# A change to a kernel

A Trainium2 kernel in Tile. Each change is traced through the code before it is run; then its result is given, and at the end why.

## The inputs

From the reference program:

~~~python
kernel_name = 'mk_xattn_ffn_d2_seqx_r8_22d154'
~~~

The reference program's inputs, by name, type and shape:

~~~text
x: float32 [32, 56, 256]
ctx_2048: float32 [32, 1500, 256]
mask_BxS2_bk0: bool [32, 1500]
L0_xattn_decay: float32 []
L0_xattn_W_in: float32 [256, 256]
L0_xattn_b_in: float32 [256]
L0_xattn_W_out: float32 [256, 256]
L0_xattn_b_out: float32 [256]
L0_xattn_gamma: float32 [256]
L0_xattn_beta: float32 [256]
L0_ffn_gate_w: float32 [16, 256]
L0_ffn_w_gate: float32 [16, 176, 256]
L0_ffn_w_up: float32 [16, 176, 256]
L0_ffn_w_down: float32 [16, 256, 176]
L1_ffn_gate_w: float32 [2, 256]
L1_ffn_w_gate: float32 [2, 1024, 256]
L1_ffn_w_up: float32 [2, 1024, 256]
L1_ffn_w_down: float32 [2, 256, 1024]
~~~

## The kernel

This version passes the check below. Parts that the changes do not touch are left out, as marked.

~~~python
from contextlib import ExitStack
import concourse.bass as bass
import concourse.tile as tile
from concourse import mybir
from concourse.masks import make_identity
from concourse._compat import with_exitstack
F32 = mybir.dt.float32
U8 = mybir.dt.uint8
BF16 = mybir.dt.bfloat16
I32 = mybir.dt.int32
AF = mybir.ActivationFunctionType
ALU = mybir.AluOpType
AX = mybir.AxisListType
ET = mybir.EngineType
PSUM = bass.MemoryType.PSUM
DRAM = bass.MemoryType.DRAM
P = 128
B, S, D, T = 32, 56, 256, 1500
KD = D // P
NP = B // 2
TOK = 2 * S
NM, JM = 3, 4
NCH = NM * JM
TS = (T - P * JM) // (NM - 1)
TD = P * JM - TS
Q = 32
NE = D // Q
CW = NCH * D
NRING, NXTRA = 5, 4
E0, F0, K0 = 16, 176, 6
# ... lines 31 to 33 left out
H0 = F0 // 2
W0 = 2 * KD * F0 + 2 * D
W1 = 2 * KD * (F1 // NQ1) + 2 * D
NL = B * S // P
NLP = Q // 2
NOT = 4 * P
# ... lines 40 to 45 stand in the diff
BIG = 1e30
GONE = -3e38
JW = 3
WIN = P * JW
LATE = T - WIN
SPAN = 2048
# ... lines 52 to 54 left out
def xattn_ffn_kernel(
    ctx: ExitStack,
    tc: tile.TileContext,
    x: bass.AP,
    cx: bass.AP,
    mask: bass.AP,
    decay: bass.AP,
    w_in: bass.AP,
    b_in: bass.AP,
    w_out: bass.AP,
    b_out: bass.AP,
    gamma: bass.AP,
    beta: bass.AP,
    gw0: bass.AP,
    wg0: bass.AP,
    wu0: bass.AP,
    wd0: bass.AP,
    gw1: bass.AP,
    wg1: bass.AP,
    wu1: bass.AP,
    wd1: bass.AP,
    out: bass.AP,
):
    nc = tc.nc
    V, A, PE, G = nc.vector, nc.scalar, nc.tensor, nc.gpsimd
    const = ctx.enter_context(tc.tile_pool(name="const", bufs=1))
    small = ctx.enter_context(tc.tile_pool(name="small", bufs=4))
    at2 = ctx.enter_context(tc.tile_pool(name="at2", bufs=2))
    dram = ctx.enter_context(tc.tile_pool(name="scratch", bufs=1, space=DRAM))
    ctx.enter_context(tc.manual_schedule(engines={ET.PE, ET.DVE, ET.Activation, ET.SP}))
    xn0 = dram.tile([NP * P, D], F32, name="xn0")
    xr0 = dram.tile([NP * P, D], F32, name="xr0")
    ys0 = dram.tile([NB0 * P, D], F32, name="ys0")
# ... lines 88 to 90 left out
    ident = const.tile([P, P], F32, name="ident")
    make_identity(nc, ident)
    ones = const.tile([P, P], F32, name="ones")
    G.memset(ones, 1.0)
    before = const.tile([P, P], F32, name="before")
    G.memset(before, 1.0)
    G.affine_select(
        out=before, in_=before, compare_op=ALU.is_gt, fill=0.0,
        base=0, pattern=[[1, P]], channel_multiplier=-1,
    )
    eps = const.tile([P, 1], F32, name="eps")
    G.memset(eps, EPS)
    valid = const.tile([P, 1], F32, name="valid")
    V.tensor_reduce(
        valid, ident.rearrange("p (h s) -> p h s", s=64)[:, :, 0:S], AX.XY, ALU.add
    )
    row = const.tile([P, 1], F32, name="row")
    V.tensor_reduce(row, before, AX.X, ALU.add)
    V.tensor_scalar(row, row, -1.0, float(P - 1), ALU.mult, ALU.add)
    lower = const.tile([P, 1], F32, name="lower")
    V.tensor_scalar(lower, row, 64.0, None, ALU.is_ge)
    tok = const.tile([P, 1], F32, name="tok")
    V.scalar_tensor_tensor(tok, lower, -float(64 - S), row, ALU.mult, ALU.add)
    far = const.tile([P, 1], F32, name="far")
    V.tensor_scalar(far, valid, -float(FAR), float(FAR - 1), ALU.mult, ALU.add)
    e16 = const.tile([P, E0], F32, name="e16")
    V.tensor_tensor_scan(e16, ones[:, 0:E0], ones[:, 0:E0], -1.0, ALU.mult, ALU.add)
    ids = const.tile([P, NP], F32, name="ids")
    V.tensor_scalar(ids, e16, float(P), row, ALU.mult, ALU.add)
    i128 = const.tile([1, NB1], F32, name="i128")
# ... lines 121 to 123 left out
    V.tensor_scalar(i128, i128, float(P), None, ALU.mult)
    xr = const.tile([P, NP, D], F32, name="xr")
    G.memset(xr, 0.0)
    gw0_sb = const.tile([P, KD, E0], F32, name="gw0_sb")
    gw1_sb = const.tile([P, KD, E1], F32, name="gw1_sb")
    sel = const.tile([P, NP, E0], F32, name="sel")
    pos = const.tile([P, NP, E0], F32, name="pos")
    lvl = const.tile([P, NP, E0], F32, name="lvl")
    idx = const.tile([P, NB0], I32, name="idx")
    ei = const.tile([1, P], I32, name="ei")
    wgt = const.tile([P, NB0], F32, name="wgt")
    slot = const.tile([P, NL, E0], F32, name="slot")
    early = const.tile([P, NP, K0], I32, name="early")
    terms = const.tile([P, WIN], BF16, name="terms")
    G.memset(terms, 0.0)
    pick = const.tile([P, B], BF16, name="pick")
    V.tensor_copy(pick, ident[:, 0:B])
# ... lines 141 to 146 stand in the diff
        nc.sync.dma_start(
            out=c.rearrange("p (m j) d -> p m (j d)", j=JM),
            in_=bass.AP(cx.tensor, b * T * D, [[JM * D, P], [TS * D, NM], [1, JM * D]]),
        )
    def start_of(b):
        return nc.sync.value_load(starts[0:1, b : b + 1], min_val=0, max_val=LATE)
    def window(p, h):
        j = (2 * p + h) % 4 * JW
        return slots[p // 2 if p < 8 else p // 2 + 1][:, j : j + JW, :]
    def load_window(b):
        nc.sync.dma_start(
            out=window(b // 2, b % 2).rearrange("p j d -> p (j d)"),
            in_=cxf[bass.ds(start_of(b) + b * T, WIN), :].rearrange("(p j) d -> p (j d)", j=JW),
        )
# ... lines 161 to 163 left out
        V.bn_stats(out=st, in_=src)
        V.bn_aggr(out=mv[:, 0:2], in_=st)
        return mv
    def inverse_root(dst, var):
        A.activation(dst, var, AF.Ln, bias=eps)
        A.activation(dst, dst, AF.Exp, scale=-0.5)
    def turned_rows(pool, ps, tag, xn):
        tp = ps.tile([P, 512], F32, tag=tag, name="tp")
        for k in range(KD):
            PE.transpose(tp[:, k * P : (k + 1) * P], xn[:, k * P : (k + 1) * P], ident)
        xT = pool.tile([P, KD, P], F32, tag="xT", name="xT")
        A.copy(xT.rearrange("p k c -> p (k c)"), tp[:, 0 : KD * P])
        return xT
    def loose(group, i):
        tc.declare_no_dep(i.ins, group=group, reason="no two rows have one place")
        tc.add_to_no_dep_group(group, i.ins)
# ... lines 180 to 191 stand in the diff
        for e in range(half):
            for c in range(2):
                r = 0
                while r < H0:
                    f = e * F0 + c * H0 + r
                    n = min(H0 - r, P - f % P)
                    o = 2 * KD * F0 + c * D
                    k = f // P
                    yield lambda r=r, n=n, e=e, o=o, f=f, k=k: nc.sync.dma_start(
                        out=w0_sb[r : r + n, e :: half, o : o + D],
                        in_=wd0[f % P : f % P + n, k :: half * F0 // P, :][:, 0:2, :],
                    )
                    r += n
    with tc.tile_pool(name="p1", bufs=1) as p1, tc.tile_pool(name="p3", bufs=3) as p3, tc.tile_pool(
        name="xn", bufs=4
    ) as xnp, tc.tile_pool(name="z", bufs=4) as zp, tc.tile_pool(name="p1_ps", bufs=5, space=PSUM) as ps, tc.tile_pool(
        name="p1_acc", bufs=2, space=PSUM
    ) as psa, tc.tile_pool(name="p1_own", bufs=1, space=PSUM) as pso, ExitStack() as p1x:
        kd = p1.tile([1, 4], F32, name="kd")
        nc.sync.dma_start(out=kd[:, 0:1], in_=decay)
        xv = x.rearrange("(p h) s d -> h s p d", h=2)
        for i in range(NRING):
            load_ctx(i, slots[i])
# ... lines 215 to 217 left out
                        out=xr[64 * h : 64 * h + S, 4 * i : 4 * i + 4, :],
                        in_=xv[h][:, 4 * i : 4 * i + 4, :],
                    )
        p0 = p1x.enter_context(ExitStack())
        pw0 = p0.enter_context(tc.tile_pool(name="p0", bufs=1))
        win_sb = pw0.tile([P, KD, D], F32, name="win_sb")
        wout_sb = pw0.tile([P, KD, D], F32, name="wout_sb")
        bin_sb = p1.tile([P, KD], F32, name="bin_sb")
        bout_sb = p1.tile([1, D], F32, name="bout_sb")
        gam = p1.tile([P, D], F32, name="gam")
        bet = p1.tile([P, D], F32, name="bet")
        for sb, w in ((win_sb, w_in), (wout_sb, w_out), (bin_sb, b_in), (bout_sb, b_out)):
            nc.gpsimd.dma_start(out=sb, in_=w)
        for sb, w in ((gam, gamma.partition_broadcast(P)), (bet, beta.partition_broadcast(P))):
            nc.gpsimd.dma_start(out=sb, in_=w)
        for sb, w in ((gw0_sb, gw0), (gw1_sb, gw1)):
            nc.gpsimd.dma_start(out=sb, in_=w)
        mrow = w0_sb[0:B, 4, 0 : T // 4].bitcast(U8)
        nc.gpsimd.dma_start(out=mrow, in_=mask)
        V.scalar_tensor_tensor(kd[:, 1:2], kd[:, 0:1], -1.0, kd[:, 0:1], ALU.mult, ALU.min)
        A.activation(kd[:, 1:2], kd[:, 1:2], AF.Exp)
# ... lines 239 to 242 left out
        flip = w0_sb[:, 15, 0:P]
        G.memset(flip, 0.0)
        G.affine_select(
# ... lines 246 to 248 left out
        crow = w0_sb[0:1, 13:15, :].rearrange("o a b -> o (a b)")[:, 0:T]
# ... lines 250 to 253 left out
        ccol = p1.tile([P, NCH], F32, name="ccol")
        cz = p1.tile([P, NCH, Q + 1], F32, name="cz")
        G.memset(cz, 0.0)
        cr = ps.tile([P, 512], F32, tag="ps", name="cr")
        for j in range(NCH):
# ... lines 259 to 264 left out
        V.tensor_copy(ccol, cr[:, 0:NCH])
        cf = ps.tile([P, 512], F32, tag="ps", name="cf")
        PE.matmul(cf[:, 0:NCH], lhsT=flip, rhs=ccol, start=True, stop=True)
        for j in range(NCH):
            V.tensor_copy(cz[:, j, 1:2], cf[:, NCH - 1 - j : NCH - j])
# ... lines 270 to 273 left out
        sel2 = p1.tile([P, Q], F32, name="sel2")
        V.tensor_reduce(sel2, ident.rearrange("p (g b) -> p b g", b=Q), AX.X, ALU.add)
# ... lines 276 to 278 left out
        def count_in(b):
            p, h = divmod(b, 2)
            if h == 0:
                keep(p, acc=psa.tile([P, 512], F32, tag="acc", name="acc"))
            acc = pend[p]["acc"]
            c = slots[b % NRING]
            for m in range(NCH // 4):
                for g in range(4):
                    j = 4 * m + g
                    PE.matmul(
                        acc[Q * g : Q * g + Q, 0:D],
                        lhsT=cz[:, j, 1 - h : 1 - h + Q], rhs=c[:, j, :],
                        start=(h == 0 and m == 0), stop=(h == 1 and m == NCH // 4 - 1),
                    )
            if b + NRING < B:
                load_ctx(b + NRING, c)
        for b in range(2):
            count_in(b)
        wiT = pw0.tile([P, KD, D], F32, name="wiT")
        for e in range(KD):
            wp = ps.tile([P, 512], F32, tag="ps", name="wp")
            for k in range(KD):
                PE.transpose(
                    wp[:, k * P : (k + 1) * P], win_sb[:, k, e * P : (e + 1) * P], ident
                )
            A.copy(wiT[:, e, :], wp[:, 0:D])
        wc = p1.tile([P, KD, D], F32, name="wc")
        for k in range(KD):
            wp = ps.tile([P, 512], F32, tag="ps", name="wp")
# ... lines 308 to 312 left out
            A.copy(wc[:, k, :], wp[:, 0:D])
        cs = p1.tile([P, 2], F32, name="cs")
        V.tensor_reduce(cs[:, 0:1], cz[:, :, 1], AX.X, ALU.add)
        cp = ps.tile([P, 512], F32, tag="ps", name="cp")
        PE.matmul(cp[:, 0:1], lhsT=ones, rhs=cs[:, 0:1], start=True, stop=True)
        V.tensor_copy(cs[:, 1:2], cp[:, 0:1])
        bcol = p1.tile([P, KD], F32, name="bcol")
        V.tensor_scalar(bcol, bin_sb, cs[:, 1:2], 1.0 / T, ALU.mult, ALU.mult)
        vp = ps.tile([P, 512], F32, tag="ps", name="vp")
        for e in range(KD):
            PE.matmul(
                vp[:, 0:D], lhsT=bcol[:, e : e + 1].to_broadcast([P, P]), rhs=wout_sb[:, e, :],
                start=(e == 0), stop=False,
            )
        PE.matmul(vp[:, 0:D], lhsT=ones[0:1, :], rhs=bout_sb, start=False, stop=True)
        cvec = p1.tile([1, D], F32, name="cvec")
        A.copy(cvec, vp[0:1, 0:D])
        sm = p1.tile([3, D], F32, name="sm")
        nc.gpsimd.dma_start(out=sm[2:3], in_=cvec)
        t3 = p1.tile([P, 3], F32, name="t3")
        V.tensor_scalar(t3[:, 0:1], lower, -1.0, 1.0, ALU.mult, ALU.add)
        V.tensor_copy(t3[:, 1:2], lower)
        V.memset(t3[:, 2:3], 1.0)
        takes = p1.tile([3, P], F32, name="takes")
        tk = ps.tile([P, 512], F32, tag="ps", name="tk")
        PE.transpose(tk[0:3, 0:P], t3, ident)
        V.tensor_copy(takes, tk[0:3, 0:P])
        p0.close()
        p2 = p1x.enter_context(tc.tile_pool(name="p2", bufs=1))
# ... lines 342 to 348 stand in the diff
        V.tensor_scalar(i99[:, 0, :], iota[:, 0:NB0], -float(NOT), None, ALU.add)
        om = p2.tile([P, 4], F32, name="om")
        V.tensor_reduce(
            om[:, 1:2], ident.rearrange("p (g o l) -> p g o l", o=2, l=NLP)[:, :, 1, :], AX.XY,
            ALU.add,
# ... lines 354 to 361 left out
        vals = p2.tile([P, NE * P], F32, name="vals")
        vals = vals.rearrange("p (i e o l) -> p i e o l", i=2, e=E0, o=2)
        owned = pso.tile([P, 4, P], F32, name="owned")
        row1 = p2.tile([P, 1], F32, name="row1")
        V.tensor_scalar(row1, row, 1.0, None, ALU.add)
        base0 = p1.tile([P, E0], F32, name="base0")
        V.memset(base0, 0.0)
        zc = {}
        st = p1.tile([P, NP, 6], F32, name="sts")
        mva = p1.tile([P, NP, 2], F32, name="mva")
        rsa = p1.tile([P, NP], F32, name="rsa")
# ... lines 373 to 377 left out
        def first_rows(o):
            for p in range(o, o + 2):
                zc[p] = zp.tile([P, D], F32, tag="z", name="z")
                G.tensor_scalar(
                    zc[p], xr[:, p, :], mva[:, p, 0:1], rsa[:, p : p + 1],
                    ALU.subtract, ALU.mult,
                )
                G.tensor_tensor(xr[:, p, :], xr[:, p, :], bet, ALU.add)
        def sum_out(p):
            acc = p3.tile([P, D], F32, tag="acc", name="acc")
            A.copy(acc, pend[p]["acc"][:, 0:D])
            keep(p, acc=acc)
        def sum_in_columns(p):
            sp = ps.tile([P, 512], F32, tag="ps", name="sp")
            for k in range(KD):
                PE.matmul(
                    sp[:, 2 * k : 2 * k + 2], lhsT=pend[p]["acc"][:, k * P : (k + 1) * P],
# ... lines 395 to 401 left out
        def projected(p):
            sT = ps.tile([P, 512], F32, tag="ps", name="sT")
# ... lines 404 to 408 left out
            A.copy(sm[0:2, :], sT[0:2, 0:D])
        def to_rows(p):
            bp = ps.tile([P, 512], F32, tag="ps", name="bp")
# ... lines 412 to 437 left out
        def turned(p):
            keep(p, xT=turned_rows(p3, ps, "ps", pend[p]["xn"]))
        def gate(p):
            lp = ps.tile([P, 512], F32, tag="ps", name="lp")
            for k in range(KD):
                PE.matmul(
                    lp[:, 0:E0], lhsT=pend[p]["xT"][:, k, :], rhs=gw0_sb[:, k, :],
# ... lines 445 to 447 left out
        def best(p):
            lg = lgs[p % 2]
            A.copy(lg[:, 0:E0], pend[p]["lp"][:, 0:E0])
# ... lines 451 to 454 left out
            V.memset(m8[:, K0:8], -BIG)
# ... lines 456 to 459 left out
            A.activation(pr, lg[:, 0:E0], AF.Exp, bias=nm[:, 0:1], accum_out=nm[:, 1:2])
            keep(p, nm=nm, pr=pr)
        def ranks(p):
            rk = ps.tile([P, 512], F32, tag="ps", name="rk")
# ... lines 464 to 466 left out
        def counted(p):
            rk = pend[p]["rk"]
            V.tensor_tensor(pos[:, p, :], rk[:, 0:E0], base0, ALU.add)
            V.tensor_tensor(base0, base0, rk[:, E0 : 2 * E0], ALU.add)
        def places(p):
            nm, pr = pend[p]["nm"], pend[p]["pr"]
            qi = small.tile([P, E0], I32, tag="qi", name="qi")
# ... lines 474 to 477 left out
            V.scalar_tensor_tensor(
                off, lvl[:, p, :], -float(P), pos[:, p, :], ALU.mult, ALU.add
# ... lines 480 to 482 left out
            V.tensor_tensor(
                v[:, :, 0, :], e16.unsqueeze(1).to_broadcast([P, E0, NLP]),
                lvl[:, p, :].unsqueeze(2).to_broadcast([P, E0, NLP]), ALU.is_equal,
            )
            V.reciprocal(nm[:, 1:2], nm[:, 1:2])
            V.scalar_tensor_tensor(
                v[:, :, 1, :], v[:, :, 0, :], nm[:, 1:2],
                pr.unsqueeze(2).to_broadcast([P, E0, NLP]), ALU.mult, ALU.mult,
            )
            A.activation(v[:, :, 0, :], v[:, :, 0, :], AF.Copy, scale=ids[:, p : p + 1])
            keep(p, off=off)
        def ones_at(p, h):
            off = pend[p]["off"][:, NE * h : NE * h + NE]
            oh = ohp.tile([P, NE, P], F32, tag="oh", name="oh")
            n = NE // 2 if h and p < NP - 1 else NE
            V.tensor_tensor(
                oh[:, 0:n], iota.unsqueeze(1).to_broadcast([P, n, P]),
                off[:, 0:n].unsqueeze(2).to_broadcast([P, n, P]), ALU.is_equal,
            )
# ... lines 502 to 514 stand in the diff
                c, g = divmod(e, 4)
                PE.matmul(
                    owned[Q * g : Q * g + Q, c, :],
                    lhsT=vals[:, p % 2, e].rearrange("p o l -> p (o l)"),
                    rhs=t["hots"][e // NE][:, e % NE, :],
                    start=(p == 0 and c == 0), stop=(p == NP - 1 and c == 3),
                )
        lgs = [p1.tile([P, E0 + 2], F32, name=f"lg{i}") for i in range(2)]
        for lg in lgs:
            G.memset(lg[:, E0 : E0 + 2], -BIG)
        first_stats(0)
        first_rows(0)
        pieces = list(w0_down_pieces())
        at_t = w0_sb[0:B, 0:2, :].rearrange("p a b -> p (a b)")[:, 0:T]
        seen = w0_sb[0:B, 2:4, :].rearrange("p a b -> p (a b)")[:, 0:T]
        ends = w0_sb[0:B, 5, 0:4]
        turns = w0_sb[0:B, 6, 0 : 4 * Q].rearrange("p (i q) -> p i q", q=Q)
        V.memset(turns, 0.0)
        V.tensor_tensor_scan(
            at_t, ones[0:B, 0:1].to_broadcast([B, T]), ones[0:B, 0:1].to_broadcast([B, T]), 0.0,
# ... lines 535 to 540 left out
        V.tensor_scalar(at_t, at_t, -1.0, float(SPAN + 1), ALU.mult, ALU.add)
# ... lines 542 to 545 left out
        V.tensor_scalar(ends[:, 2:3], ends[:, 1:2], -1.0, float(SPAN), ALU.mult, ALU.add)
        V.tensor_scalar(turns[:, 0, 0:1], ends[:, 2:3], float(LATE), None, ALU.min)
        V.tensor_scalar(
            turns[:, 1, 0:1], ends[:, 0:1], turns[:, 0, 0:1], float(WIN), ALU.subtract, ALU.is_gt
# ... lines 550 to 553 left out
        V.tensor_reduce(turns[0:1, 0, 0:1], turns[0:1, 3, :], AX.X, ALU.max)
        V.tensor_copy(bad, turns[0:1, 0, 0:1])
        def some_pieces(n):
            for _ in range(n):
                if pieces:
                    pieces.pop(0)()
        for p in range(NP):
# ... lines 561 to 574 left out
            if p >= 3:
                ones_at(p - 3, 1)
            if p >= 1:
                second_norm(p - 1)
                away(p - 1)
                some_pieces(1)
# ... lines 581 to 586 stand in the diff
                counted(p - 2)
                places(p - 2)
            if p >= 1:
                gate(p - 1)
            to_rows(p)
            if p < 3:
                first_stats(4 * p + 4)
            if p >= 1:
                best(p - 1)
# ... lines 596 to 628 stand in the diff
        V.tensor_tensor_scan(
            slot.rearrange(flat), ones[:, 0:1].to_broadcast([P, NL * E0]), real.rearrange(flat),
            0.0, ALU.mult, ALU.add,
        )
        at_ = vals[:, NP % 2]
        V.scalar_tensor_tensor(
            at_[0:1, :, 0, 0:NL].rearrange("p e l -> p l e"), real[0:1], -float(NOT),
            slot[0:1], ALU.mult, ALU.add,
        )
        A.copy(at_[0:1, :, 1, 0:NL], at_[0:1, :, 0, 0:NL])
        bp = ps.tile([P, 512], F32, tag="ps", name="bp")
        for c in range(4):
            PE.matmul(
                bp[:, c : c + 1],
# ... lines 643 to 652 stand in the diff
        own, hot = hot[:, 0 : 4 * P].rearrange("p (c r) -> p c r", c=4), hot[:, 4 * P :]
        hot = hot[:, 0 : 8 * NB0].rearrange("p (c b) -> p c b", c=4)
        V.tensor_tensor(
# ... lines 656 to 664 stand in the diff
                PE.matmul(
                    bl[:, o * P : o * P + NB0], lhsT=own[:, c, :],
                    rhs=hot[:, c, o * NB0 : (o + 1) * NB0], start=(c == 0), stop=(c == 3),
                )
        ex = p2.tile([P, 1], F32, name="ex")
        of_level = p2.tile([P, NL, E0], F32, name="of_level")
        V.scalar_tensor_tensor(
            real, e16.unsqueeze(1).to_broadcast([P, NL, E0]), float(W0), real, ALU.mult, ALU.mult
        )
        V.scalar_tensor_tensor(
            of_level, slot, row1, real, ALU.is_equal, ALU.mult, accum_out=ex
# ... lines 676 to 691 stand in the diff
                at[i] = PE.value_load(
                    ei[0:1, i : i + 1], min_val=0, max_val=w.shape[1] - nq * piece
                )
            gu = pgu.tile([P, 512], F32, tag="gu", name="gu")
            for k in range(KD):
                PE.matmul(
                    gu[:, 0 : 2 * fp], lhsT=xT[i][:, k, :],
                    rhs=w[:, bass.ds(at[i] + (u * piece + k * 2 * fp), 2 * fp)],
                    start=(k == 0), stop=(k == KD - 1),
                )
            sg = wk.tile([P, fp], F32, tag="sg", name="sg")
            A.activation(sg, gu[:, 0:fp], AF.Silu)
            hs[i, u] = wk.tile([P, fp], F32, tag="hs", name="hs")
            up = gu[:, fp : 2 * fp]
            if wgt is None:
                V.tensor_tensor(hs[i, u], sg, up, ALU.mult)
            else:
                V.scalar_tensor_tensor(hs[i, u], sg, wgt[:, i : i + 1], up, ALU.mult, ALU.mult)
        def turn(i, u):
            tp = pht.tile([P, 512], F32, tag="ht", name="tp")
            a = hs.pop((i, u))
            for c in range(2):
                PE.transpose(tp[0:h, c * P : (c + 1) * P], a[:, c * h : (c + 1) * h], ident)
            hT[i, u] = wk.tile([h, 2 * P], F32, tag="hT", name="hT")
            V.tensor_copy(hT[i, u], tp[0:h, 0 : 2 * P])
        def down(i, u):
            if u == 0:
                y[i] = py.tile([P, 512], F32, tag="y", name="y")
            a = hT.pop((i, u))
            for c in range(2):
                PE.matmul(
                    y[i][:, 0:D], lhsT=a[:, c * P : (c + 1) * P],
                    rhs=w[0:h, bass.ds(at[i] + (u * piece + doff + c * D), D)],
                    start=(u == 0 and c == 0), stop=(u == nq - 1 and c == 1),
# ... lines 726 to 736 stand in the diff
            if 0 <= t - 1 < len(units):
                turn(*units[t - 1])
            if t < len(units) and units[t][1] == nq // 2 and units[t][0] + 1 < nb:
                i = units[t][0] + 1
                if i + ahead - 1 < nb:
                    xb[i + ahead - 1] = rows_of(i + ahead - 1)
                xT[i] = turned_rows(wk, ptr, "tr", xb.pop(i))
# ... lines 744 to 750 stand in the diff
        rows = -(-TOK * (p + 1) * K0 * 7 // (E0 * 6))
        return E0 * (-(-rows // P))
    soon = [p for p in range(NP) if blocks_by(p) <= NB0 - 12]
    NS = len(soon)
    NR = 10
    def result(pool, p, k, n, at):
        g = pool.tile([P, D], F32, tag="g", name="g")
        G.indirect_dma_start(
            out=g, out_offset=None, in_=ys0[0 : n * P, :],
            in_offset=bass.IndirectOffsetOnAxis(ap=at[:, p, k : k + 1], axis=0),
# ... lines 761 to 764 left out
        V.bn_stats(out=st, in_=src)
        V.bn_aggr(out=mv[:, 0:2], in_=st)
    def roots_by_steps(mv, n=1):
        m, v, y, r = (mv[..., i] if n > 1 else mv[:, i : i + 1] for i in range(4))
        i = y.bitcast(I32)
        yield lambda: V.tensor_scalar(v, v, EPS, None, ALU.add)
        yield lambda: V.tensor_scalar(i, v.bitcast(I32), 1, None, ALU.logical_shift_right)
        yield lambda: V.tensor_scalar(i, i, -1.0, float(0x5F3759DF), ALU.mult, ALU.add)
        c = small.tile([P, NP], F32, tag="nw", name="c")[:, 0:n]
        for _ in range(3):
# ... lines 775 to 784 left out
    def normed(dst, src, mv):
        A.activation(dst, src, AF.Identity, bias=mv[:, 3:4], scale=mv[:, 2:3])
# ... lines 787 to 790 left out
    def queries(p, pool, ps, tag, xn):
        tp = ps.tile([P, 512], F32, tag=tag, name="tp")
        for k in range(KD):
            PE.transpose(tp[:, k * P : (k + 1) * P], xn[:, k * P : (k + 1) * P], ident)
        xqs[p] = pool.tile([P, KD, P], F32, tag="xq", bufs=2, name="xq")
        A.activation(
            xqs[p].rearrange("p k c -> p (k c)"), tp[:, 0:D], AF.Copy, scale=ISC
        )
    def turn(p, i, ps, tag, on):
        h, k = divmod(i, KD)
        tp = ps.tile([P, 512], F32, tag=tag, name="tp")
        for j in range(JW):
            PE.transpose(
                tp[:, j * P : (j + 1) * P], window(p, h)[:, j, k * P : (k + 1) * P], ident
            )
        on(cTs[p][:, h, k, :], tp[:, 0:WIN])
    xqs, cTs = {}, {}
    cpool = slots[4].rearrange("p j d -> p (j d)").rearrange(
# ... lines 809 to 815 left out
    ), tc.tile_pool(name="f0", bufs=3) as wk, tc.tile_pool(name="f0r", bufs=1) as rt, tc.tile_pool(
        name="f0x", bufs=8
    ) as xbp, tc.tile_pool(name="res0", bufs=6) as resp, tc.tile_pool(
        name="f0_tr", bufs=2, space=PSUM
    ) as ptr, tc.tile_pool(name="f0_gu", bufs=2, space=PSUM) as pgu, tc.tile_pool(
        name="f0_ht", bufs=2, space=PSUM
    ) as pht, tc.tile_pool(name="f0_y", bufs=2, space=PSUM) as py:
# ... lines 823 to 825 left out
        def rows_of(i):
            xb = xbp.tile([P, D], F32, tag="xb", name="xb")
            G.indirect_dma_start(
                out=xb, out_offset=None, in_=xn0,
                in_offset=bass.IndirectOffsetOnAxis(ap=idx[:, i : i + 1], axis=0),
            )
            return xb
        def done(i, y):
            yb = xbp.tile([P, D], F32, tag="yb", bufs=8, name="yb")
            A.copy(yb, y[:, 0:D])
            nc.sync.dma_start(out=ys0[i * P : (i + 1) * P, :], in_=yb)
# ... lines 837 to 839 left out
        def ways(a, b):
# ... lines 841 to 844 left out
            for l in range(levels_of(b - 1)):
                yield lambda l=l: V.scalar_tensor_tensor(
                    rt1[:, q] if l else ra[:, q], lvl[:, q], float(l), over(slot[:, l, :]),
# ... lines 848 to 851 left out
            yield lambda: V.tensor_tensor(ra[:, q], ra[:, q], lvl[:, q], ALU.subtract)
            yield lambda: V.scalar_tensor_tensor(
                ra[:, q], ra[:, q], float(P), pos[:, q], ALU.mult, ALU.add
# ... lines 855 to 860 left out
            yield lambda: V.tensor_scalar(
                t8s[:, q, 0:K0], t8s[:, q, 0:K0], -1.0, 0.0, ALU.add, ALU.max
            )
            limits = {p: blocks_by(p) if p in soon else NB0 for p in range(a, b)}
            for n_ in sorted(set(limits.values())):
                ps_ = [p for p in limits if limits[p] == n_]
                yield lambda g=slice(ps_[0], ps_[-1] + 1), n_=n_: V.tensor_scalar(
                    early[:, g], t8s[:, g, 0:K0], float(n_ * P - 1), None, ALU.min
# ... lines 869 to 873 left out
        wrow = rt.tile([B, WIN], U8, name="wrow")
        def for_second_sort():
            V.tensor_tensor(gcol, gw1_sb[:, :, 0], gw1_sb[:, :, 1], ALU.subtract)
            gdp = ptr.tile([P, 512], F32, tag="tr", name="gdp")
            for k in range(KD):
                PE.matmul(
                    gdp[:, k * P : (k + 1) * P], lhsT=gcol[:, k : k + 1].to_broadcast([P, P]),
                    rhs=ident, start=True, stop=True,
                )
            V.tensor_copy(gd, gdp[:, 0:D])
            V.tensor_scalar(toks, e16, float(TOK), tok, ALU.mult, ALU.add)
            V.tensor_scalar(far1, far, 1.0, None, ALU.add)
        def late_or_bad():
            V.tensor_tensor(
                t8s[:, 0:NS, 0:K0], t8s[:, 0:NS, 0:K0], early[:, 0:NS], ALU.subtract
            )
            V.tensor_reduce(gcol[:, 0:1], t8s[:, 0:NS, 0:K0], AX.XY, ALU.max)
            lp = ptr.tile([P, 512], F32, tag="tr", name="lp")
# ... lines 892 to 901 stand in the diff
                if sums and sums[0][0] <= t:
                    _, p, k, g = sums.pop(0)
                    V.tensor_tensor(xr[:, p, :], xr[:, p, :], g, ALU.add)
                    if k == K0 - 1:
                        stats_into(mvq[:, p], xr[:, p, :])
# ... lines 907 to 909 left out
        def side(t):
            if t == NB0 - 4:
                for_second_sort()
            if t == NB0 - 5:
                late_or_bad()
            if t > 1:
                for _ in range(3):
# ... lines 917 to 928 stand in the diff
                    out=wrow[b : b + 1, :], in_=mask[b : b + 1, bass.ds(start_of(b), WIN)]
                )
            if t == 56:
                G.tensor_scalar(terms[0:B], wrow, BIG, -BIG, ALU.mult, ALU.add)
            if 60 <= t < 68:
# ... lines 934 to 936 left out
                turn(p, i, ptr, "tr", V.tensor_copy if i % 2 else A.copy)
            if t % 3 == 0 and 0 < t - 3 * NRING <= NB1:
                j = t - 3 * NRING
# ... lines 940 to 944 left out
            for _ in range(1 if t < NB0 - 11 else 2):
                if todo and todo[0][0] <= t:
                    _, p, k = todo.pop(0)
                    sums.append((t + 3, p, k, result(resp, p, k, blocks_by(p), early)))
            if t == NB0 - 7:
                steps[NR] = list(roots_by_steps(mvq[:, 2:NR], NR - 2))
            for p in list(steps):
                for _ in range(4):
                    if steps[p]:
                        steps[p].pop(0)()
            if t in xns:
                p = xns[t]
                xns[t] = query_rows(p, rt)
# ... lines 958 to 964 stand in the diff
    w1_sb = ring[:, 0:4, :].rearrange("p s (u w) -> p (s u) w", w=W1)
    fq = F1 // NQ1
    def load_w1():
        for m, w in ((0, wg1), (1, wu1)):
            for k in range(KD):
# ... lines 970 to 977 left out
    so = ctx.enter_context(tc.tile_pool(name="so", bufs=1))
    payp = ctx.enter_context(tc.tile_pool(name="pay", bufs=9))
    with tc.manual_schedule(
        engines={ET.PE, ET.DVE, ET.Activation, ET.SP, ET.Pool}
    ), tc.tile_pool(name="at", bufs=2) as at, tc.tile_pool(name="ex", bufs=1) as ex, tc.tile_pool(name="at_x", bufs=4, space=PSUM) as px, tc.tile_pool(
        name="at_sc", bufs=1, space=PSUM
    ) as psc, tc.tile_pool(name="at_pt", bufs=2, space=PSUM) as ppt, tc.tile_pool(
        name="at_o", bufs=1, space=PSUM
    ) as po:
        for i in range(NXTRA):
            slots.append(ex.tile([P, NCH, D], F32, name=f"extra{i}"))
        A.preload_act_table_set("natural_log_exp_and_others")
        gap = so.tile([1, 1], F32, name="gap")
        for b in range(B // 2, B):
            load_window(b)
        def scores(p):
            sps = psc.tile([P, 512], F32, tag="sp", name="sp")
            cT, xq = cTs.pop(p), xqs.pop(p)
# ... lines 996 to 1009 left out
        def highest(sps):
            nb = small.tile([P, 4], F32, tag="nb", name="nb")
            V.tensor_reduce(nb[:, 0:1], sps[:, 0:WIN], AX.X, ALU.max, negate=True)
            return nb
        def softmax(sps, nb):
            sc = at.tile([P, WIN], F32, tag="sc", name="sc")
            A.activation(sc, sps[:, 0:WIN], AF.Exp, bias=nb[:, 0:1], accum_out=nb[:, 1:2])
            return sc
        def inverse(nb):
            V.reciprocal(nb[:, 1:2], nb[:, 1:2])
            V.scalar_tensor_tensor(
                nb[:, 2:3], nb[:, 0:1], 0.5 * BIG, nb[:, 1:2], ALU.is_lt, ALU.mult
            )
        def turned(sc):
            pT = at.tile([P, JW, P], F32, tag="pT", name="pT")
            tp = ppt.tile([P, 512], F32, tag="pt", name="tp")
            for j in range(JW):
                PE.transpose(tp[:, j * P : (j + 1) * P], sc[:, j * P : (j + 1) * P], ident)
# ... lines 1028 to 1145 left out
        def rows_of1(i, pool, tag):
            xb1[i] = pool.tile([P, WP], F32, tag=tag, name="xb1")
            g = G.indirect_dma_start(
                out=xb1[i], out_offset=None, in_=xs1,
                in_offset=bass.IndirectOffsetOnAxis(ap=idx1[:, i : i + 1], axis=0),
# ... lines 1151 to 1155 left out
        def added(p, k):
            G.indirect_dma_start(
                out=xr[:, p, :], out_offset=None, in_=ys0[0 : NB0 * P, :],
                in_offset=bass.IndirectOffsetOnAxis(ap=early[:, p, k : k + 1], axis=0),
                compute_op=ALU.add,
            )
        todo = [(p, k) for k in range(K0) for p in range(NS, NP)]
        mvs, four = {}, []
        held = None
        for p in range(NP + 1):
# ... lines 1166 to 1181 left out
            if p < NP:
                nb = highest(sps)
# ... lines 1184 to 1225 left out
    with tc.tile_pool(name="f1", bufs=3) as wk, tc.tile_pool(
        name="f1_tr", bufs=2, space=PSUM
    ) as ptr, tc.tile_pool(name="f1_gu", bufs=2, space=PSUM) as pgu, tc.tile_pool(
        name="f1_ht", bufs=2, space=PSUM
    ) as pht, tc.tile_pool(name="f1_y", bufs=2, space=PSUM) as py:
# ... lines 1231 to 1248 left out
        def done1(i, y):
            xb = xb1.pop(i)
# ... lines 1251 to 1265 left out
    with tc.tile_pool(name="d", bufs=2) as dp, tc.tile_pool(name="d1", bufs=1) as d1, tc.tile_pool(
        name="d_tr", bufs=2, space=PSUM
    ) as ptr, tc.tile_pool(name="d_gu", bufs=2, space=PSUM) as pgu, tc.tile_pool(
        name="d_ht", bufs=2, space=PSUM
    ) as pht, tc.tile_pool(name="d_y", bufs=2, space=PSUM) as py:
        xTs = d1.tile([P, NP, KD, P], F32, name="xTs")
        cw = d1.tile([P, NP, E0], F32, name="cw")
        for p in range(NP):
# ... lines 1274 to 1276 left out
            tp = ptr.tile([P, 512], F32, tag="tr", name="tp")
# ... lines 1278 to 1280 left out
            lp = ptr.tile([P, 512], F32, tag="tr", name="lp")
# ... lines 1282 to 1293 left out
        for e in range(E0):
# ... lines 1295 to 1307 left out
            for p in range(NP):
                gu = pgu.tile([P, 512], F32, tag="gu", name="gu")
# ... lines 1310 to 1315 left out
                sg = dp.tile([P, F0], F32, tag="sg", name="sg")
                A.activation(sg, gu[:, 0:F0], AF.Silu)
                V.tensor_tensor(sg, sg, gu[:, F0 : 2 * F0], ALU.mult)
                tp = pht.tile([P, 512], F32, tag="ht", name="tp")
                for c in range(2):
                    PE.transpose(tp[0:H0, c * P : (c + 1) * P], sg[:, c * H0 : (c + 1) * H0], ident)
                hT = dp.tile([H0, 2 * P], F32, tag="hT", name="hT")
# ... lines 1323 to 1332 left out
    with tc.tile_pool(name="g", bufs=2) as gp, tc.tile_pool(name="g1", bufs=1) as g1, tc.tile_pool(
        name="g_tr", bufs=2, space=PSUM
    ) as ptr, tc.tile_pool(name="g_gu", bufs=2, space=PSUM) as pgu, tc.tile_pool(
        name="g_y", bufs=1, space=PSUM
    ) as py:
# ... lines 1338 to 1343 left out
        for p in range(NP):
# ... lines 1345 to 1348 left out
            xT = turned_rows(gp, ptr, "tr", normal(xr[:, p, :]))
# ... lines 1350 to 1354 left out
            for h in range(2):
# ... lines 1356 to 1365 left out
                for c, n in rows:
                    tp = ptr.tile([P, 512], F32, tag="tr", name="tp")
# ... lines 1368 to 1374 left out
                    sp = pgu.tile([P, 512], F32, tag="gu", name="sp")
# ... lines 1376 to 1385 left out
            nb = small.tile([P, 3], F32, tag="nb", name="nb")
# ... lines 1387 to 1394 left out
            for c, n in rows:
                tp = ptr.tile([P, 512], F32, tag="tr", name="tp")
# ... lines 1397 to 1419 left out
            xT = turned_rows(gp, ptr, "tr", xn)
            y = py.tile([P, 512], F32, tag="y", name="y")
            for u in range(NU1):
                gu = pgu.tile([P, 512], F32, tag="gu", name="gu")
                for k in range(KD):
                    PE.matmul(
                        gu, lhsT=xT[:, k, :], rhs=w1_sb[:, u, 2 * k * fq : 2 * (k + 1) * fq],
                        start=(k == 0), stop=(k == KD - 1),
                    )
                sg = gp.tile([P, fq], F32, tag="sg", name="sg")
# ... lines 1430 to 1434 left out
                tp = ptr.tile([P, 512], F32, tag="tr", name="tp")
                for c in range(2):
                    PE.transpose(tp[:, c * P : (c + 1) * P], sg[:, c * P : (c + 1) * P], ident)
                hT = gp.tile([P, 2 * P], F32, tag="hT", name="hT")
# ... lines 1439 to 1451 left out
def kernel(**inputs):
# ... lines 1453 to 1482 left out
    for name, v in feeds:
        v = np.ascontiguousarray(v)
        arrays[f"in_{name}"] = v
        args.append(
            nc.dram_tensor(
# ... lines 1488 to 1490 left out
    args.append(nc.dram_tensor("out_0", (B, S, D), F32, kind="ExternalOutput").ap())
# ... lines 1492 to 1495 left out
~~~

## The check

Each version is built for the chip and then run in the instruction-level simulator with its race detector on. The run must end, and the outputs must be finite and agree with the reference within bounds. A version can fail by a data race, a semaphore race, a deadlock, NaN or inf, wrong values, a read of memory that it has not written, or a refusal by the build. The simulator fills memory that was never written with NaN and refuses most reads of bytes that still belong to an earlier tile. Tile gives a tile its slot at its first write; tiles of one tag take their slots in the order in which the code first writes them, while other ready work may be reordered; a deadlock over slots is found when the kernel is built.

## Change 1, to the kernel above

~~~diff
--- before.py
+++ after.py
@@ -40,6 +40,7 @@
 NBW = (B * S * K0 + E0 * (P - 1)) // P
 NB0 = NBW - E0 // 4
 NY1 = 3
+PC = 8
 NB1 = B * S // P + 1
 WP = 2 * D + 2
 EPS = 1e-5
@@ -141,6 +142,7 @@
     mvq = const.tile([P, NP, 4], F32, name="mvq")
     starts = const.tile([1, B], I32, name="starts")
     bad = const.tile([1, 1], I32, name="bad")
+    lack = const.tile([1, E0], F32, name="lack")
     ring = const.tile([P, NRING, CW], F32, name="ring")
     slots = [ring[:, i, :].rearrange("p (j d) -> p j d", d=D) for i in range(NRING)]
     def load_ctx(b, c):
@@ -180,12 +182,12 @@
     A.preload_act_table_set("natural_log_exp_and_others")
     w0p = ctx.enter_context(ExitStack())
     w0_sb = w0p.enter_context(tc.tile_pool(name="w0", bufs=1)).tile([P, E0, W0], F32, name="w0_sb")
-    def load_w0_up():
+    def load_w0_up(a, b):
         for m, w in ((0, wg0), (1, wu0)):
             for k in range(KD):
                 nc.sync.dma_start(
-                    out=w0_sb[:, :, (2 * k + m) * F0 : (2 * k + m + 1) * F0],
-                    in_=w[:, k, :].rearrange("p (e f) -> p e f", f=F0),
+                    out=w0_sb[:, a:b, (2 * k + m) * F0 : (2 * k + m + 1) * F0],
+                    in_=w[:, k, a * F0 : b * F0].rearrange("p (e f) -> p e f", f=F0),
                 )
     def w0_down_pieces():
         half = E0 // 2
@@ -342,7 +344,7 @@
         ohp = p1x.enter_context(tc.tile_pool(name="oh", bufs=2))
         lev = p2.tile([P, NL, E0], F32, name="lev")
         for l in range(NL):
-            G.memset(lev[:, l, :], float(l * P))
+            G.memset(lev[:, l, :], float(l * P) if l else -1.0)
         iota = p1.tile([P, P], F32, name="iota")
         V.tensor_tensor_scan(iota, ones, ones, 0.0, ALU.mult, ALU.add)
         i99 = p2.tile([P, 2, NB0], F32, name="i99")
@@ -502,13 +504,23 @@
             for i in range(n, NE):
                 G.tensor_scalar(oh[:, i, :], iota, off[:, i : i + 1], None, ALU.is_equal)
             pend[p].setdefault("hots", []).append(oh)
-        def busy(n):
-            for _ in range(n):
-                d = psa.tile([P, 512], F32, tag="acc", name="d")
-                PE.matmul(
-                    d, lhsT=ident, rhs=slots[B % NRING][:, 0:2, :].rearrange("p j d -> p (j d)"),
-                    start=True, stop=True,
-                )
+        idx0 = p1.tile([P, E0], I32, name="idx0")
+        wgt0 = p1.tile([P, E0], F32, name="wgt0")
+        cut = p1.tile([1, E0], F32, name="cut")
+        def first_table():
+            V.tensor_scalar(cut, base0[0:1, :], float(P), None, ALU.min)
+            own0 = ohp.tile([P, NE, P], F32, tag="oh", name="oh")[:, 0:4, :]
+            A.copy(own0.rearrange("p c r -> p (c r)"), owned.rearrange("p c r -> p (c r)"))
+            bl = ps.tile([P, 512], F32, tag="ps", name="bl")
+            for o in range(2):
+                for c in range(4):
+                    PE.matmul(
+                        bl[:, o * E0 + 4 * c : o * E0 + 4 * c + 4], lhsT=own0[:, c, :],
+                        rhs=ident.rearrange("p (g o l) -> p o l g", o=2, l=NLP)[:, o, 0, :],
+                        start=True, stop=True,
+                    )
+            V.tensor_copy(idx0, bl[:, 0:E0])
+            V.tensor_copy(wgt0, bl[:, E0 : 2 * E0])
         def sorted_in(p, h=None):
             t = pend[p]
             for e in range(E0) if h is None else range(NE * h, NE * h + NE):
@@ -581,6 +593,8 @@
             projected(p)
             if p >= 3:
                 sorted_in(p - 3)
+            if p - 3 == PC - 1:
+                first_table()
             if p >= 1:
                 turned(p - 1)
             if p >= 2:
@@ -596,33 +610,108 @@
             if p % 2 == 0 and p + 2 < NP:
                 first_rows(p + 2)
             if p == NP - 3:
-                load_w0_up()
+                load_w0_up(0, 4)
+                load_w0_up(4, 12)
             if p > NP - 3:
                 some_pieces(6)
+            if p == NP - 1:
+                some_pieces(len(pieces))
+                load_w0_up(12, E0)
+        ewk = p1x.enter_context(tc.tile_pool(name="ewk", bufs=2))
+        xbs = [slots[3][:, j, :] for j in range(NCH)] + [slots[4][:, j, :] for j in range(4)]
+        ybs = [slots[4][:, 4 + j, :] for j in range(8)]
+        exT, egu, ehs, ehT = {}, {}, {}, {}
+        def soon_rows(n):
+            for _ in range(n):
+                i = len(egot)
+                if i < E0:
+                    egot.append(i)
+                    G.indirect_dma_start(
+                        out=xbs[i], out_offset=None, in_=xn0[0 : PC * P, :],
+                        in_offset=bass.IndirectOffsetOnAxis(ap=idx0[:, i : i + 1], axis=0),
+                    )
+        egot, eat = [], [0]
+        def soon_turned(i):
+            exT[i] = turned_rows(ewk, ps, "ps", xbs[i])
+        def soon_step():
+            t = eat[0]
+            eat[0] += 1
+            if 0 <= t - 1 < E0:
+                i = t - 1
+                gu = egu.pop(i)
+                sg = ewk.tile([P, F0], F32, tag="sg", name="sg")
+                A.activation(sg, gu[:, 0:F0], AF.Silu)
+                ehs[i] = ewk.tile([P, F0], F32, tag="hs", name="hs")
+                V.scalar_tensor_tensor(
+                    ehs[i], sg, wgt0[:, i : i + 1], gu[:, F0 : 2 * F0], ALU.mult, ALU.mult
+                )
+            if t < E0:
+                egu[t] = psa.tile([P, 512], F32, tag="acc", name="gu")
+                xT = exT.pop(t)
+                for k in range(KD):
+                    PE.matmul(
+                        egu[t][:, 0 : 2 * F0], lhsT=xT[:, k, :],
+                        rhs=w0_sb[:, t, 2 * k * F0 : 2 * (k + 1) * F0],
+                        start=(k == 0), stop=(k == KD - 1),
+                    )
+            if 0 <= t - 1 < E0:
+                tp = ps.tile([P, 512], F32, tag="ps", name="tp")
+                a = ehs.pop(t - 1)
+                for c in range(2):
+                    PE.transpose(tp[0:H0, c * P : (c + 1) * P], a[:, c * H0 : (c + 1) * H0], ident)
+                ehT[t - 1] = ewk.tile([H0, 2 * P], F32, tag="hT", name="hT")
+                A.copy(ehT[t - 1], tp[0:H0, 0 : 2 * P])
+            if t + 1 < E0:
+                soon_turned(t + 1)
+            if 0 <= t - 2 < E0:
+                i = t - 2
+                y = ps.tile([P, 512], F32, tag="ps", name="y")
+                a = ehT.pop(i)
+                for c in range(2):
+                    o = 2 * KD * F0 + c * D
+                    PE.matmul(
+                        y[:, 0:D], lhsT=a[:, c * P : (c + 1) * P], rhs=w0_sb[0:H0, i, o : o + D],
+                        start=(c == 0), stop=(c == 1),
+                    )
+                yb = ybs[i % 8]
+                A.copy(yb, y[:, 0:D])
+                nc.sync.dma_start(out=ys0[i * P : (i + 1) * P, :], in_=yb)
         last = NP - 1
+        soon_rows(2)
         first_norm(last)
+        soon_turned(0)
         ones_at(NP - 3, 0)
         residual(last)
+        soon_rows(2)
         ones_at(NP - 3, 1)
         second_root(last)
         ranks(NP - 2)
         second_norm(last)
         away(last)
-        some_pieces(len(pieces))
+        soon_step()
+        soon_rows(2)
         sorted_in(NP - 3, 0)
         turned(last)
         sorted_in(NP - 3, 1)
         gate(last)
-        busy(1)
+        soon_step()
+        soon_rows(2)
         counted(NP - 2)
         places(NP - 2)
         best(last)
+        soon_step()
+        soon_rows(2)
         ranks(last)
         for h in range(2):
             ones_at(NP - 2, h)
+        soon_step()
+        soon_rows(2)
         for h in range(2):
             sorted_in(NP - 2, h)
         counted(last)
+        V.scalar_tensor_tensor(
+            lack, base0[0:1, :], float(P), cut, ALU.min, ALU.subtract
+        )
         real = p2.tile([P, NL, E0], F32, name="real")
         V.tensor_tensor(real, base0.unsqueeze(1).to_broadcast([P, NL, E0]), lev, ALU.is_gt)
         flat = "p l e -> p (l e)"
@@ -643,10 +732,12 @@
                 lhsT=at_[0:1, 4 * c : 4 * c + 4].rearrange("p e o l -> p (e o l)"),
                 rhs=ones[0:1, 0:1], start=True, stop=True,
             )
-        busy(1)
+        soon_step()
+        soon_rows(4)
         places(last)
         for h in range(2):
             ones_at(last, h)
+            soon_step()
         blk = p2.tile([P, 4], F32, name="blk")
         V.tensor_copy(blk, bp[:, 0:4])
         hot = slots[B % NRING].rearrange("p j d -> p (j d)")
@@ -656,9 +747,11 @@
             hot, i99.rearrange("p o b -> p (o b)").unsqueeze(1).to_broadcast([P, 4, 2 * NB0]),
             blk.unsqueeze(2).to_broadcast([P, 4, 2 * NB0]), ALU.is_equal,
         )
+        soon_step()
         for h in range(2):
             sorted_in(last, h)
         A.copy(own.rearrange("p c r -> p (c r)"), owned.rearrange("p c r -> p (c r)"))
+        soon_step()
         bl = ps.tile([P, 512], F32, tag="ps", name="bl")
         for o in range(2):
             for c in range(4):
@@ -676,16 +769,17 @@
         )
         ep = ps.tile([P, 512], F32, tag="ps", name="ep")
         PE.transpose(ep[0:1, 0:P], ex, ident)
-        busy(2)
         V.tensor_copy(idx, bl[:, 0:NB0])
         V.tensor_copy(wgt, bl[:, P : P + NB0])
         V.tensor_copy(ei, ep[0:1, 0:P])
-    def expert_blocks(nb, nq, f, w, ei, wk, ptr, pgu, pht, py, rows_of, done, ahead, wgt=None, side=None, xT0=None):
+        while eat[0] < E0 + 2:
+            soon_step()
+    def expert_blocks(nb, nq, f, w, ei, wk, ptr, pgu, pht, py, rows_of, done, ahead, wgt=None, side=None, xT0=None, first=0):
         fp = f // nq
         h = fp // 2
         doff = 2 * KD * fp
         piece = doff + 2 * D
-        units = [(i, u) for i in range(nb) for u in range(nq)]
+        units = [(i, u) for i in range(first, nb) for u in range(nq)]
         xT, at, hs, hT, y = {}, {}, {}, {}, {}
         def gate_up(i, u):
             if u == 0:
@@ -726,11 +820,11 @@
                 )
             if u == nq - 1:
                 done(i, y.pop(i))
-        xb = {i: rows_of(i) for i in range(min(ahead, nb))}
-        xT[0] = xT0 or turned_rows(wk, ptr, "tr", xb[0])
-        xb.pop(0)
+        xb = {i: rows_of(i) for i in range(first, min(first + ahead, nb))}
+        xT[first] = xT0 or turned_rows(wk, ptr, "tr", xb[first])
+        xb.pop(first)
         if side:
-            side(-1)
+            side(first - 1)
         for t in range(len(units) + 2):
             if t < len(units):
                 gate_up(*units[t])
@@ -744,7 +838,7 @@
             if t >= 2:
                 down(*units[t - 2])
             if side:
-                side(t)
+                side(first + t)
     def levels_of(p):
         return (TOK * (p + 1) - 1) // P + 1
     def blocks_by(p):
@@ -892,10 +986,12 @@
             PE.transpose(lp[0:1, 0:P], gcol[:, 0:1], ident)
             V.tensor_reduce(t8s[0:1, 0, 0:1], lp[0:1, 0:P], AX.X, ALU.max)
             V.tensor_scalar(bad, t8s[0:1, 0, 0:1], 0.0, bad, ALU.is_gt, ALU.max)
+            V.tensor_reduce(lack[:, 0:1], lack, AX.X, ALU.max)
+            V.tensor_scalar(bad, lack[:, 0:1], 0.0, bad, ALU.is_gt, ALU.max)
             V.tensor_scalar(
                 bad, slot[0:1, NL - 1, E0 - 1 : E0], float(NB0), bad, ALU.is_gt, ALU.max
             )
-        todo = [(blocks_by(p) + 4, p, k) for p in soon for k in range(K0)]
+        todo = [(max(blocks_by(p) + 4, E0 + 8), p, k) for p in soon for k in range(K0)]
         sums = []
         def summed(t, n):
             for _ in range(n):
@@ -917,12 +1013,13 @@
                     if ways_:
                         next_ = ways_.pop(0)
                         next_()
-            if 0 < t <= B // 2:
-                load_window(t - 1)
-            if t == B // 2 + 1:
+            if t == E0 - 1:
                 nc.sync.dma_start(
                     out=xr0.rearrange("(p r) d -> r p d", r=P), in_=xr,
                 )
+            if 0 <= t - E0 < B // 4:
+                for h in range(2):
+                    load_window(2 * (t - E0) + h)
             if 0 < t - B // 2 - 1 <= B:
                 b = t - B // 2 - 2
                 nc.sync.dma_start(
@@ -958,7 +1055,7 @@
                 queries(p, at2, ptr, "tr", xns[t])
         expert_blocks(
             NB0, 1, F0, w0_sb.rearrange("p e w -> p (e w)"), ei,
-            wk, ptr, pgu, pht, py, rows_of, done, 7, wgt, side,
+            wk, ptr, pgu, pht, py, rows_of, done, 7, wgt, side, None, E0,
         )
         assert not ways_ and not todo and not sums and not steps[NR]
     w0p.close()
~~~

### Trace

1. Hunks in order.
- `PC = 8`, and `lack` [1,16] F32 in `const`.
- `load_w0_up(a, b)`: expert slices of `w0_sb`.
- `lev[:, 0, :]` becomes -1.
- `busy` goes. New: `idx0`, `wgt0`, `cut` in `p1`, and `first_table`, which uses tags `oh` and `ps` and reads `owned`.
- The loop calls `first_table()` at p = 10 and loads w0 in three parts.
- New pool `ewk` (bufs=2: xT, sg, hs, hT). `xbs`/`ybs` lie in ring slots 3 and 4, `soon_step` uses `acc` and `ps` banks, and `ys0` rows 0..2047 are written.
- `lack` is computed after `counted(last)`, and `soon_step` calls are spread through the tail.
- `expert_blocks` gets `first`, called with E0 = 16.
- `late_or_bad` reads `lack`; `todo` starts at 24; the `xr0` store is at t = 15; window loads run at t = 16..23.

2. Does block i < 16 really equal level 0 of expert i? With `lev` = -1, `base0 > -1` is always 1, so the running sum over (l, e) gives `slot[0, e]` = e + 1. Blocks 0..15 are fixed. `blocks_by(0)` is 16, in line with this.

3. Which counts does `cut` hold? At p = 10 the sequence is `sorted_in(7)`, `first_table()`, then `counted(8)`. `counted(7)` ran at p = 9, so `base0` and `owned` both cover pairs 0..7. Rows of level 0 that arrive later make `min(base0,128) - cut` positive and set `bad`.

4. Table extraction. Expert e = 4c + g puts its ids at partition 32g + l and its weights at 32g + 16 + l of `owned`. The rhs `ident...[:, o, 0, :]` picks columns 32g + 16o, four of them; the output column is 16o + 4c + g. Each of the 8 matmuls is start/stop on its own 4 columns. Start clears bits and not data, and nothing accumulates in `bl`, so all 32 columns survive. `idx0` and `wgt0` then read columns that were written.

5. Is a read of `owned` before its `stop` harmful? The Trainium skill's PSUM page allows a synchronised read of a partial sum in the middle of a group. ACT reads, PE continues with `sorted_in(8)`, and Tile orders the two on the bank. The copy neither sets nor clears bits, so the group goes on correctly.

6. Tag `oh`, two slots: both `hots` of pair 7 are consumed by `sorted_in(7)` before `own0` is first written. `own0` [:, 0:4] is fully written by the copy and read only there. No cycle.

7. Ring slots. The last contexts are b = 28 in slot 3 and b = 29 in slot 4; `hot` uses slot 32 % 5 = 2. `xbs` takes the 12 chunks of slot 3 and chunks 0..3 of slot 4; `ybs` takes chunks 4..11. They are disjoint, and `yb` reuse after 8 steps is a tracked tile access.

8. `ps` banks: 5 + 2 + 1 = 8, unchanged. Could `bp`, held until `V.tensor_copy(blk, ...)`, block the steps between? In each step `tp`, the turned `tp` and `y` are each followed directly by the ACT copy that frees them. Slots come from a free pool, so the remaining four serve. `rk` and `lp` held across a step still leave room. `acc`: `gu` of t-1 is read before `gu` of t is written, with 2 slots.

9. Expert pipeline: t = 0 runs gate/up 0 and turns row block 1; t = 1 runs silu 0, gate/up 1, hT 0 and turn 2; t = 17 runs only `down` of 15. `soon_rows` asks 2+2+2+2+2+2+4 = 16 before that. `soon_turned(t+1)` at t = 0 needs `xbs[1]`, fetched by the first `soon_rows(2)`. The closing `while eat[0] < E0 + 2` finishes it.

10. Second phase: NB0 = 12784//128 - 4 = 95. Units are 16..94, so side runs t = 15..96. Window loads cover b = 0..15, pairs 0..7, slots 0..3, before `turn` at t = 60. `result` first reads `early` at t = 24, after 30 pops of `ways_` (57 at t = 20 before). The grouping of `ways_` is in left-out lines, so this is not settled here.

11. SBUF space while `ewk` is open, per partition, 32-byte rounding, printed tiles only.
`const`: ring 5 × 12288 = 61440; xr 16384; sel, pos, lvl 3072; ident, ones, before 1536; idx and wgt 768; ei 512; slot 896; early 384; terms 768; the rest about 1024. Together about 86784.
`w0`: W0 = 704 + 512 = 1216, × 16 × 4 = 77824. Running sum 164608.
`at2` xq 2048 and `small` (nb, qi, nw) 640: 167296.
`p1`: bout, gam, bet 3072; cz 1600; wc 2048; cvec and sm 2048; takes and iota 1024; sts 384; small ones 800. About 10976, sum 178272.
`p3`: acc and xT, 3 buffers each, 6144: 184416.
`xn` 4 × 1024 and `z` 4 × 1024: 192608.
`p2`: lev 896, i99 768, vals 4096, real 896, of_level 896, four small 128. 7680, sum 200288.
`oh`: 2 × 4096 = 8192. Sum 208480.

12. Does the old kernel fit? The Trainium skill's SBUF page gives 224 KiB less 16 KiB of DMA scratch, about 208 KiB. The old total leaves about 4500 bytes for tags in the left-out lines (m8, off, nm, pr, st, mv and more). It fits narrowly, in keeping with scratch borrowed from `w0_sb` and ring slots.

13. Growth: `ewk` = 2 × (1024 + 704 + 704 + 1024) = 6912; `idx0`, `wgt0`, `cut`, `lack` 64 each = 256. Is any pool closed to make room? `p0` (6144 bytes) was already closed before `p2`, and its space is not counted above. `p3`, `xnp`, `zp`, `p1`, `p2` and `ohp` are all open when `ewk` is entered, and `w0_sb` is live. The sum is 208480 + 7168 = 215648, about 2,800 bytes over the limit of about 212,800 before any hidden tag. The one estimated entry is `xn`, whose tiles are in left-out lines; with `bufs=4` and a `[P, D]` row, 4096 is expected. The scratch size could be set differently in the unprinted `kernel` body; that is not visible.

14. Operand legality: `V.scalar_tensor_tensor(ehs, sg, wgt0, gu)` has one PSUM tensor input; the Pool gathers touch SBUF and DRAM only; `lack` reduced into its own first element is one reduction output.

15. Weighing: table, levels, pipeline and bank use hold. The remaining doubts are the unseen `ways_` order and the space. The space sum comes first, since it would stop the build, and exceeds the stated usable size on printed tiles alone. The forecast is a refusal for lack of SBUF when `ewk` is allocated, with the unseen scratch setting as the main reservation.

Verdict before the run: the build refuses it (chance of passing: 40 in 100).

### Result

The version was refused by the build.

~~~text
ValueError: Not enough space for pool "ewk" with 6.75 kb per partition, max_allocated=0 in MemoryType.SB. There was 0.5625 kb per partition left
  Pool allocated at kernel.py:620
  line 1590, in kernel: xattn_ffn_kernel(tc, *args)
~~~

## Trying a fix

Step 13 found this: `ewk` needs 6912 bytes, the message's 6.75 kb, with 0.5625 kb left. One repair is to supply storage for eight buffers without new space. `slots[0]`, last filled by context 30, has no printed use between the loop and the window loads.

~~~diff
--- before.py
+++ after.py
@@ -618,5 +618,6 @@
                 some_pieces(len(pieces))
                 load_w0_up(12, E0)
-        ewk = p1x.enter_context(tc.tile_pool(name="ewk", bufs=2))
+        def work(kind, i, n=D, rows=P):
+            return slots[0][0:rows, 2 * kind + i % 2, 0:n]
         xbs = [slots[3][:, j, :] for j in range(NCH)] + [slots[4][:, j, :] for j in range(4)]
         ybs = [slots[4][:, 4 + j, :] for j in range(8)]
@@ -633,5 +634,10 @@
         egot, eat = [], [0]
         def soon_turned(i):
-            exT[i] = turned_rows(ewk, ps, "ps", xbs[i])
+            tp = ps.tile([P, 512], F32, tag="ps", name="tp")
+            for k in range(KD):
+                PE.transpose(tp[:, k * P : (k + 1) * P], xbs[i][:, k * P : (k + 1) * P], ident)
+            xT = work(0, i)
+            A.copy(xT, tp[:, 0 : KD * P])
+            exT[i] = xT.rearrange("p (k c) -> p k c", k=KD)
         def soon_step():
             t = eat[0]
@@ -640,7 +646,7 @@
                 i = t - 1
                 gu = egu.pop(i)
-                sg = ewk.tile([P, F0], F32, tag="sg", name="sg")
+                sg = work(1, i, F0)
                 A.activation(sg, gu[:, 0:F0], AF.Silu)
-                ehs[i] = ewk.tile([P, F0], F32, tag="hs", name="hs")
+                ehs[i] = work(2, i, F0)
                 V.scalar_tensor_tensor(
                     ehs[i], sg, wgt0[:, i : i + 1], gu[:, F0 : 2 * F0], ALU.mult, ALU.mult
@@ -660,5 +666,5 @@
                 for c in range(2):
                     PE.transpose(tp[0:H0, c * P : (c + 1) * P], a[:, c * H0 : (c + 1) * H0], ident)
-                ehT[t - 1] = ewk.tile([H0, 2 * P], F32, tag="hT", name="hT")
+                ehT[t - 1] = work(3, t - 1, 2 * P, H0)
                 A.copy(ehT[t - 1], tp[0:H0, 0 : 2 * P])
             if t + 1 < E0:
~~~

Eight chunks of the ring's first slot replace the pool, two per kind as before, so no SBUF is added. Reuse by parity comes after the last use in program order, and Tile tracks it on `ring`, as it does for `xbs` and `ybs`; the window loads come later. The chief risk is a second fault hidden so far: with 30 pops of `ways_` before t = 24 instead of 57, `early` may be unwritten, or the final assertion may find `ways_` not empty. Chance of passing: 66 in 100.

The patched version stopped with an error in the simulator.

~~~text
RuntimeError: Attempt to read from psum tensor owned_332 but that data is in the middle of an accumulation group. 
~~~

### A second try, on top of the first

The first fault is gone: the build completed without `ewk`, and a fault that it hid now shows. The message names `owned`, read inside an accumulation group. `sorted_in` opens that group at p = 0 and passes `stop` only for p == NP - 1 and c == 3, while `first_table` copies `owned` to `own0` right after `sorted_in(7)`. Step 5 allowed that read, which holds for the chip, but the check refuses it. The line at fault is that copy against the single `stop`. One repair is to end the group at pair 7 and still carry its sums to the last read. Keeping `own0` until then would cost 2 KiB, so identity matmuls open the second group from it, one for each quadrant.

~~~diff
--- before.py
+++ after.py
@@ -512,4 +512,10 @@
             own0 = ohp.tile([P, NE, P], F32, tag="oh", name="oh")[:, 0:4, :]
             A.copy(own0.rearrange("p c r -> p (c r)"), owned.rearrange("p c r -> p (c r)"))
+            for g in range(4):
+                PE.matmul(
+                    owned[Q * g : Q * g + Q].rearrange("p c r -> p (c r)"),
+                    lhsT=ident[:, Q * g : Q * g + Q],
+                    rhs=own0.rearrange("p c r -> p (c r)"), start=True, stop=False,
+                )
             bl = ps.tile([P, 512], F32, tag="ps", name="bl")
             for o in range(2):
@@ -530,5 +536,5 @@
                     lhsT=vals[:, p % 2, e].rearrange("p o l -> p (o l)"),
                     rhs=t["hots"][e // NE][:, e % NE, :],
-                    start=(p == 0 and c == 0), stop=(p == NP - 1 and c == 3),
+                    start=(p == 0 and c == 0), stop=(p in (PC - 1, NP - 1) and c == 3),
                 )
         lgs = [p1.tile([P, E0 + 2], F32, name=f"lg{i}") for i in range(2)]
~~~

The stop at c == 3 closes each quadrant at pair 7 just as the old one does at the last pair, so the copy reads finished sums. The four seed matmuls write all 512 columns and set their bits; pairs 8 to 15 then add, and the old stop ends the group. No space is added. The remaining risk is what has not yet run: the count of `ways_` pops before `early` is read at t = 24, and the assertion that they run out. Chance of passing: 66 in 100.

The patched version passed the check.

The pass confirms that the copy reads sums the check accepts and that the buffers in `slots[0]` fit; the patched version was not run on a chip. The first patch removes the real fault, the lack of SBUF space. The second only answers the check: by the skill's PSUM page the mid-group read was allowed on the chip, and there `last_mm` has no observable effect, so the numbers on a chip would be the same without it. It costs four more PE matmuls; no part of the change is lost. Saving `own0` and adding it at the last read was another way, though its 2 KiB exceed the 0.5625 kb left. The "30 pops" stand before the read in `side(24)`, not "before t = 24", where only 27 do.

## Why change 1 failed

Pools that are open together must fit in one partition. The first message shows it, and the Trainium skill's SBUF page gives about 208 KiB usable. Before the change the printed lines opened no further pool in this region after `ohp`, and scratch was borrowed from `w0_sb` and ring slots, so the region fitted. The new tiles `idx0`, `wgt0`, `cut` and `lack`, 256 bytes in all, are not decisive: giving them back leaves the pool far too large.

The second rule is the check's: PSUM data is not to be read while its accumulation group is open. The second message shows it. The skill's PSUM page allows a synchronised read of a partial sum on hardware, so here the check is stricter than the chip. Before the change, the printed lines read `owned` only after `sorted_in(last, h)` had ended the groups. Once a group has been ended early, one way to carry its sums on is an identity matmul with `start=True` that puts them back, since that matmul overwrites the columns and sets their bits.

On a chip. The build refuses this version, so no program exists and nothing reaches a chip.

The trace in hindsight. The forecast was right. The sum of steps 11 and 13, 215648 against about 212,800, decided it. It includes 4096 bytes for `xn`, estimated from left-out lines, as step 13 says; without them it is 211552, under the limit. So step 15 is wrong that the size is exceeded "on printed tiles alone". The shortage in the message, 6336 bytes, is larger than the roughly 2,800 of the sum, which fits further tags in left-out lines. The result settles the doubt about the scratch setting: it left no room for the pool.

Step 5 is right about hardware but did not ask what the check accepts; the first patch brought that refusal to light. Step 10 left the order of `ways_` open, and step 6 rests on left-out calls of `ones_at`. The patched version passed with both as they stand, so neither stops it under the check, though no run tested either alone.

To carry over. When a change opens a new SBUF pool inside a region where many pools are still held, multiply its tags by `bufs` and add them to every open pool. If the printed tiles alone pass about 208 KiB per partition, left-out tags can only make it worse. When a change reads a PSUM tensor earlier than before, find the `stop` that precedes the read, and ask of the check as well as of the chip whether a read in mid-group is accepted.
